# A change to a kernel

A Trainium2 kernel in Tile for eight cores. Each change is traced through the code before it is run; then its result is given, and at the end why.

## The inputs

From the reference program:

~~~python
kernel_name = 'mk_macaron_d1_jaxref_r8_55cd96'
~~~

The reference program's inputs, by name, type and shape, before any split over the cores:

~~~text
L0_attn_x: bfloat16 [8, 512, 128]
L0_attn_w_qkv: bfloat16 [3072, 128]
L0_attn_w_fproj: bfloat16 [64, 32]
L0_attn_b_fproj: bfloat16 [64]
L0_attn_w_out: bfloat16 [128, 1024]
L0_attn_b_out: bfloat16 [128]
L0_ffn_gate_w: bfloat16 [8, 128]
L0_ffn_we_gate: bfloat16 [8, 128, 128]
L0_ffn_we_up: bfloat16 [8, 128, 128]
L0_ffn_we_down: bfloat16 [8, 128, 128]
L0_ffn_ws_gate: bfloat16 [256, 128]
L0_ffn_ws_up: bfloat16 [256, 128]
L0_ffn_ws_down: bfloat16 [128, 256]
~~~

## The kernel

This version passes the check below.

~~~python
import math
from contextlib import ExitStack
import numpy as np
import concourse.bass as bass
import concourse.tile as tile
from concourse import mybir
FP32 = mybir.dt.float32
BF16 = mybir.dt.bfloat16
FP16 = mybir.dt.float16
ACT = mybir.ActivationFunctionType
ALU = mybir.AluOpType
AX = mybir.AxisListType
ENG = mybir.EngineType
T = 4
H = 16
E = 8
CAP = math.ceil(1.25 * 4096 * 2 / 8)
def input_shard_spec():
    eight = ("core_a", "core_b", "hbm")
    return {
        "L0_attn_x": (eight, None, None),
        "L0_attn_w_qkv": (eight, None),
        "L0_attn_w_out": (None, eight),
        "L0_ffn_we_gate": (eight, None, None),
        "L0_ffn_we_up": (eight, None, None),
        "L0_ffn_we_down": (eight, None, None),
    }
def _tables():
    n, d = 512, 64
    freqs = np.float32(10000.0) ** (-np.arange(0, d, 2, dtype=np.float32) / np.float32(d))
    pos = np.arange(n, dtype=np.float32)
    ang = (pos[:, None] * freqs).astype(np.float32)
    sin = np.repeat(np.sin(ang), 2, axis=-1)
    cos = np.repeat(np.cos(ang), 2, axis=-1)
    ff = np.arange(1, 17, dtype=np.float32)
    pf = (pos[:, None] * ff).astype(np.float32)
    four = np.concatenate([np.sin(pf), np.cos(pf)], axis=-1)
    perm = np.array([4 * (j % 128) + j // 128 for j in range(n)])
    cosT = np.tile(cos[perm].T, (2, 1))
    sinT = np.tile(sin[perm].T, (2, 1))
    fourT = np.concatenate([four[perm].T, np.ones((1, n))], axis=0)
    return cosT.astype(np.float16), sinT.astype(np.float16), fourT.astype(np.float16)
def kernel(tc, ins, outs):
    nc = tc.nc
    out = outs[0]
    import ml_dtypes
    x = ins["L0_attn_x"]
    groups = [list(range(8))]
    cosT, sinT, fourT = _tables()
    lt_np = np.zeros((64, 128), np.float16)
    for c in range(8):
        lt_np[8 * c : 8 * c + c] = 1.0
    rope_d = nc.inline_tensor(np.concatenate([cosT, sinT], axis=1), "rope")
    four_d = nc.inline_tensor(fourT, "four")
    lt_d = nc.inline_tensor(lt_np, "ltm")
    pid = nc.sync.partition_id()
    with ExitStack() as st:
        cp = st.enter_context(tc.tile_pool(name="const", bufs=1))
        wp = st.enter_context(tc.tile_pool(name="work", bufs=2))
        ps = st.enter_context(tc.tile_pool(name="ps", bufs=2, space=bass.MemoryType.PSUM))
        st.enter_context(
            tc.manual_schedule(engines={ENG.PE, ENG.Activation, ENG.DVE, ENG.Pool, ENG.SP})
        )
        def bankA(shape, dt=FP32, name="a"):
            return ps.tile(shape, dt, tag="A", name=name)
        def bankB(shape, dt=FP32, name="b"):
            return ps.tile(shape, dt, tag="B", name=name)
        def bankC(shape, dt=FP32, name="c"):
            return ps.tile(shape, dt, tag="C", name=name)
        mm = nc.tensor.matmul
        warm = cp.tile([128, 512], BF16, name="warm")
        nc.vector.memset(warm[:], 0.0)
        xb = cp.tile([128, T, 128], BF16, name="xb")
        nc.sync.dma_start(out=xb[:], in_=x[0, :, :].rearrange("(p t) d -> p t d", t=T))
        nc.scalar.preload_act_table_set("natural_log_exp_and_others")
        id32 = cp.tile([128, 128], FP32, name="id32_sb")
        nc.gpsimd.memset(id32[:], 0.0)
        nc.gpsimd.affine_select(
            out=id32[:], in_=id32[:], compare_op=ALU.not_equal, fill=1.0, base=0, pattern=[[-1, 128]], channel_multiplier=1
        )
        idb = cp.tile([128, 128], BF16, name="idb")
        nc.vector.tensor_copy(idb[:], id32[:])
        ident = idb[:]
        id16 = cp.tile([128, 128], FP16, name="id16")
        nc.vector.tensor_copy(id16[:], id32[:])
        ident16 = id16[:]
        ones16t = cp.tile([128, 128], FP16, name="ones16t")
        nc.vector.memset(ones16t[:], 1.0)
        ones16 = ones16t[:]
        tri = cp.tile([128, 128], FP16, name="tri_sb")
        nc.gpsimd.affine_select(
            out=tri[:], in_=ones16, compare_op=ALU.is_gt, fill=0.0, base=0, pattern=[[1, 128]], channel_multiplier=-1
        )
        tris = tri[:]
        def load_rows(name, n, eng):
            t = cp.tile([128, n, 128], BF16, name="raw_" + name)
            src = ins["L0_ffn_" + name]
            ap = src[:, :] if len(src.shape) == 2 else src[:, :, :].rearrange("e i h -> (e i) h")
            eng.dma_start(out=t[:], in_=ap.rearrange("(p n) h -> p n h", n=n))
            return t
        r_weg = load_rows("we_gate", 1, nc.sync)
        r_weu = load_rows("we_up", 1, nc.sync)
        r_wsg = load_rows("ws_gate", 2, nc.sync)
        r_wsu = load_rows("ws_up", 2, nc.sync)
        r_wed = load_rows("we_down", 1, nc.sync)
        r_wo = cp.tile([128, 128], BF16, name="raw_wo")
        nc.sync.dma_start(out=r_wo[:], in_=ins["L0_attn_w_out"][:, :])
        gw = cp.tile([8, 128], BF16, name="gw")
        nc.sync.dma_start(out=gw[:], in_=ins["L0_ffn_gate_w"][:, :])
        r_qkv = cp.tile([128, 3, 128], BF16, name="raw_qkv")
        nc.sync.dma_start(out=r_qkv[:], in_=ins["L0_attn_w_qkv"][:, :].rearrange("(n p) h -> p n h", p=128))
        r_wsd = cp.tile([128, 256], BF16, name="raw_wsd")
        nc.sync.dma_start(out=r_wsd[:], in_=ins["L0_ffn_ws_down"][:, :])
        ltc = cp.tile([8, 128], FP16, name="ltc")
        nc.sync.dma_start(out=ltc[:], in_=lt_d[bass.ds(pid * 8, 8), :])
        rope = cp.tile([128, 1024], FP16, name="rope_sb")
        nc.sync.dma_start(out=rope[:], in_=rope_d[:, :])
        four = cp.tile([33, 512], FP16, name="four_sb")
        nc.sync.dma_start(out=four[:], in_=four_d[:, :])
        wf = cp.tile([128, 33], BF16, name="wf")
        for k in range(2):
            nc.sync.dma_start(out=wf[k * 64 : (k + 1) * 64, 0:32], in_=ins["L0_attn_w_fproj"][:, :])
            nc.sync.dma_start(out=wf[k * 64 : (k + 1) * 64, 32:33], in_=ins["L0_attn_b_fproj"][:].unsqueeze(1))
        bo = cp.tile([128, 128], BF16, name="bo")
        nc.sync.dma_start(out=bo[:], in_=ins["L0_attn_b_out"][:].unsqueeze(0).to_broadcast([128, 128]))
        V = cp.tile([128, T, H, 65], BF16, name="V")
        nc.gpsimd.memset(V[:, :, :, 64:65], 1.0)
        eps = cp.tile([128, 1], FP32, name="eps")
        nc.gpsimd.memset(eps[:], 1e-5)
        def pe_warm(n):
            pw = bankB([128, 512], name="pw")
            for _ in range(n):
                mm(pw[:], warm[:, 0:128], warm[:], start=True, stop=True)
        def rsqrt(dst, var):
            n = var.shape[-1]
            ve = wp.tile([128, n], FP32, tag="ve%d" % n, bufs=4, name="ve")
            nc.scalar.activation(ve[:], var, ACT.Ln, bias=eps[:])
            nc.scalar.activation(dst, ve[:], ACT.Exp, scale=-0.5)
        class LnRouter:
            def __init__(self, srcs, name):
                self.srcs = srcs
                mv = self.mv = wp.tile([128, T, 2], FP32, tag="mv", name="mv")
                s6 = wp.tile([128, T, 6], FP32, tag="s6r", name="s6r")
                for t in range(T):
                    nc.vector.bn_stats(s6[:, t, :], srcs[t])
                for t in range(T):
                    nc.vector.bn_aggr(mv[:, t, :], s6[:, t, :])
                self.rstd = wp.tile([128, T], FP32, tag="rstd", name="rstd")
                rsqrt(self.rstd[:], mv[:, :, 1])
                self.xn = [wp.tile([128, 128], FP32, tag="xn%d" % t, name="xn") for t in range(T)]
                self.x16 = cp.tile([128, 512], FP16, name="x16_" + name)
                self.xlo = cp.tile([128, 512], FP16, name="xlo_" + name)
                self.pt = {}
            def bias(self):
                self.nb = wp.tile([128, T], FP32, tag="nb", name="nb")
                nc.vector.scalar_tensor_tensor(self.nb[:], self.mv[:, :, 0], -1.0, self.rstd[:], ALU.mult, ALU.mult)
            def norm(self, t, act=False, eng=nc.vector):
                if act:
                    nc.scalar.activation(
                        self.xn[t][:], self.srcs[t], ACT.Identity, scale=self.rstd[:, t : t + 1], bias=self.nb[:, t : t + 1]
                    )
                else:
                    eng.tensor_scalar(
                        self.xn[t][:], self.srcs[t], self.mv[:, t, 0:1], self.rstd[:, t : t + 1], ALU.subtract, ALU.mult
                    )
            def turn(self, k):
                pt = self.pt[k] = bankC([128, 2, 128], name="ptx")
                for j in range(2):
                    nc.tensor.transpose(pt[:, j, :], self.xn[2 * k + j][:], id32[:])
            def high(self, k, act=False):
                sl = slice(k * 256, (k + 1) * 256)
                flat = self.pt[k][:].rearrange("p t d -> p (t d)")
                (nc.scalar.copy if act else nc.vector.tensor_copy)(self.x16[:, sl], flat)
            def low(self, k):
                sl = slice(k * 256, (k + 1) * 256)
                flat = self.pt[k][:].rearrange("p t d -> p (t d)")
                nc.vector.tensor_tensor(self.xlo[:, sl], flat, self.x16[:, sl], ALU.subtract)
        class W:
            pass
        w = W()
        class Router:
            def __init__(self, x16, xlo, name):
                self.name = name
                pl = self.pl = bankC([128, T, 8], name="pl")
                for t in range(T):
                    sl = slice(t * 128, (t + 1) * 128)
                    mm(pl[:, t, :], x16[:, sl], w.gate[:], start=True, stop=False)
                    mm(pl[:, t, :], xlo[:, sl], w.gate[:], start=False, stop=True)
            def choose(self):
                self.choose_a()
                self.choose_b()
            def choose_a(self):
                lg = self.lg = wp.tile([128, T, 8], FP32, tag="lg", name="lg")
                nc.vector.tensor_copy(lg[:], self.pl[:])
                self.mx = mx = wp.tile([128, T, 8], FP32, tag="mx", name="mx")
                for t in range(T):
                    nc.vector.max(mx[:, t, :], lg[:, t, :])
            def choose_b(self):
                lg, mx = self.lg, self.mx
                mask = self.mask = wp.tile([128, T, 8], FP16, tag="mask", name="mask")
                nc.vector.tensor_tensor(mask[:], lg[:], mx[:, :, 1:2].to_broadcast([128, T, 8]), ALU.is_ge)
                pre = self.pre = wp.tile([128, T + 1, 8], FP16, tag="pre", name="pre")
                with nc.allow_low_precision("small integers"):
                    nc.vector.reduce_sum(pre[:, T, :], mask[:].rearrange("p t e -> p e t"), axis=AX.X)
                nc.gpsimd.memset(pre[:, 0, :], 0.0)
            def count(self):
                self.pc = bankC([1, 8], name="pc")
                mm(self.pc[:], ones16[:, 0:1], self.pre[:, T, :], start=True, stop=True)
            def share(self):
                mine = cp.tile([1, 8], FP16, name="mine_" + self.name)
                nc.vector.tensor_copy(mine[:], self.pc[:])
                every = self.every = cp.tile([8, 8], FP16, name="every_" + self.name)
                with tc.collective(replica_groups=groups, shared_outs=[every[:]], sems=1) as cc:
                    (recv,) = cc.sems
                    cc.remote_dma_broadcast_einops(every[:], mine[:], remote_sem=recv, repeat="R p f -> S (R p) f")
                    cc.wait_inc(recv, 16, acquire=[every[:]])
            def prefix(self):
                for t in range(T - 1):
                    nc.gpsimd.tensor_tensor(self.pre[:, t + 1, :], self.pre[:, t, :], self.mask[:, t, :], ALU.add)
            def weights(self):
                s12 = wp.tile([128, T, 1], FP32, tag="s12", name="s12")
                nc.vector.tensor_tensor(s12[:], self.mx[:, :, 0:1], self.mx[:, :, 1:2], ALU.add)
                z = wp.tile([128, T, 8], FP32, tag="z", name="z")
                nc.vector.scalar_tensor_tensor(
                    z[:], self.lg[:], 2.0, s12[:].to_broadcast([128, T, 8]), ALU.mult, ALU.subtract
                )
                th = self.th = wp.tile([128, T, 8], FP32, tag="th", name="th")
                nc.scalar.activation(th[:], z[:], ACT.Tanh, scale=0.5)
            def weights2(self):
                w2 = wp.tile([128, T, 8], FP32, tag="w2", name="w2")
                nc.gpsimd.tensor_scalar(w2[:], self.th[:], 0.5, 0.5, ALU.mult, ALU.add)
                self.comb = wp.tile([128, T, 8], FP32, tag="comb", name="comb")
                nc.gpsimd.tensor_tensor(self.comb[:], w2[:], self.mask[:], ALU.mult)
            def positions(self):
                pp = self.pp = bankC([128, T, 8], name="pp")
                bc = lambda a, n: a.unsqueeze(1).to_broadcast([n, T, 8])
                mm(pp[:], tris, bc(self.pre[:, T, :], 128), start=True, stop=False)
                mm(pp[:], ident16, self.pre[:, 0:T, :], start=False, stop=False)
                mm(pp[:], ltc[:], bc(self.every[:], 8), start=False, stop=True)
                self.ck = wp.tile([128, T, 8], FP32, tag="ck", name="ck")
                nc.vector.scalar_tensor_tensor(self.ck[:], pp[:], float(CAP), self.comb[:], ALU.is_lt, ALU.mult)
        gl = {}
        def glu_mm(j, x16):
            if j < 3 or j % 2 == 0:
                gu = bankA([128, 2, 512], name="gu")
                pg, pu = gu[:, 0, :], gu[:, 1, :]
            else:
                pg, pu = bankB([128, 512], name="pg")[:], bankC([128, 512], name="pu")[:]
            wg = w.sg[:, j, :] if j < 2 else wex[:, j - 2, 0, :]
            wu = w.su[:, j, :] if j < 2 else wex[:, j - 2, 1, :]
            mm(pg, wg, x16[:], start=True, stop=True)
            mm(pu, wu, x16[:], start=True, stop=True)
            gl[j] = (pg, pu)
        def glu_silu(j, pool=False):
            pg, pu = gl[j]
            sg = wp.tile([128, 512], FP16, tag="sg", bufs=4, name="sg")
            nc.scalar.activation(sg[:], pg, ACT.Silu)
            if pool:
                u = wp.tile([128, 512], FP16, tag="u", name="u")
                nc.scalar.copy(u[:], pu)
                pu = u[:]
            gl[j] = (sg, pu)
        def glu_h(j, hs, pool=False):
            sg, pu = gl[j]
            h = wp.tile([128, 512], FP16, tag="h%d" % j, bufs=1, name="h")
            (nc.gpsimd if pool else nc.vector).tensor_tensor(h[:], pu, sg[:], ALU.mult)
            hs[j] = h
        def glu(j, x16, hs, pool=False):
            glu_mm(j, x16)
            glu_silu(j, pool)
            glu_h(j, hs, pool)
        def down_mm(t, hs):
            sl = slice(t * 128, (t + 1) * 128)
            eo = [bankB([128, 4, 128], name="eo"), bankC([128, 4, 128], name="eo")]
            for e in range(8):
                mm(eo[e // 4][:, e % 4, :], hs[2 + e][:, sl], dwo[:, e, 0, :], start=True, stop=True)
            return eo
        def down_scale(t, eo, ck, act):
            sc = [wp.tile([128, 4, 128], FP16, tag="sc%d" % k, name="sc") for k in range(2)]
            for k in range(2):
                if k == 1 and act:
                    for e in range(4):
                        nc.scalar.mul(sc[1][:, e, :], eo[1][:, e, :], ck[:, t, 4 + e : 5 + e])
                else:
                    sl = slice(4 * k, 4 * k + 4)
                    nc.vector.tensor_tensor(
                        sc[k][:], eo[k][:], ck[:, t, sl].unsqueeze(2).to_broadcast([128, 4, 128]), ALU.mult
                    )
            return sc
        def down_shared(t, hs, resid):
            sl = slice(t * 128, (t + 1) * 128)
            py = bankA([128, 128], name="py")
            for j in range(2):
                mm(py[:], hs[j][:, sl], w.sd[:, j, :], start=(j == 0), stop=False)
            if resid is not None:
                mm(py[:], ident, resid, start=False, stop=False)
            return py
        def down_acc(py, sc):
            for e in range(8):
                mm(py[:], ident, sc[e // 4][:, e % 4, :], start=False, stop=(e == 7))
        w.gate = cp.tile([128, 8], BF16, name="T_gate")
        w.sg = cp.tile([128, 2, 128], BF16, name="T_sg")
        w.su = cp.tile([128, 2, 128], BF16, name="T_su")
        w.sd = cp.tile([128, 2, 128], BF16, name="T_sd")
        exmine = cp.tile([128, 2, 128], BF16, name="exmine")
        dwomine = cp.tile([128, 2, 128], BF16, name="dwomine")
        wmine = cp.tile([128, 6, 128], BF16, name="wmine")
        wex = cp.tile([128, 8, 2, 128], BF16, name="wex")
        dwo = cp.tile([128, 8, 2, 128], BF16, name="dwo")
        wall = cp.tile([128, 8, 6, 128], BF16, name="wall")
        def turn(*srcs):
            pt = bankB([128, len(srcs), 128], BF16, name="pt")
            for j, a in enumerate(srcs):
                nc.tensor.transpose(pt[:, j, :], a, ident)
            return pt
        def t_attn():
            pt = turn(*(r_qkv[:, j, :] for j in range(3)))
            nc.vector.tensor_copy(wmine[:, 0:3, :], pt[:])
            rv = wmine[:, 3:6, :].rearrange("p c (h i) -> p c h i", h=2)
            sv = wmine[:, 0:3, :].rearrange("p c (h i two) -> p c h i two", h=2, two=2)
            nc.gpsimd.tensor_scalar(rv[:, :, :, 0:32], sv[:, :, :, :, 1], -1.0, 0.0, ALU.mult, ALU.add)
            nc.gpsimd.tensor_copy(rv[:, :, :, 32:64], sv[:, :, :, :, 0])
        def share(dst, src):
            with tc.collective(replica_groups=groups, shared_outs=[dst[:]], sems=1) as cc:
                (recv,) = cc.sems
                cc.remote_dma_broadcast_einops(
                    dst[:].rearrange("p r c d -> p r (c d)"), src[:].rearrange("p c d -> p (c d)"),
                    remote_sem=recv, repeat="R p f -> S p R f",
                )
                cc.wait_inc(recv, 16, acquire=[dst[:]])
        def block(g):
            return wall[:, g // 3, g % 3, :]
        def rblock(g):
            return wall[:, g // 3, 3 + g % 3, :]
        pe_warm(5)
        pex = turn(r_weg[:, 0, :], r_weu[:, 0, :])
        nc.scalar.copy(exmine[:], pex[:])
        share(wex, exmine)
        pts = turn(r_wsg[:, 0, :], r_wsg[:, 1, :], r_wsu[:, 0, :], r_wsu[:, 1, :])
        l0 = LnRouter([xb[:, t, :] for t in range(T)], "f1")
        nc.scalar.preload_act_table(ACT.Silu)
        l0.norm(0)
        l0.norm(1)
        l0.norm(3, eng=nc.gpsimd)
        l0.norm(2)
        l0.turn(0)
        l0.turn(1)
        nc.vector.tensor_copy(w.sg[:], pts[:, 0:2, :])
        nc.scalar.copy(w.su[:], pts[:, 2:4, :])
        l0.high(0)
        l0.high(1, True)
        pdo = turn(r_wed[:, 0, :], r_wo[:])
        nc.scalar.mul(dwomine[:, 0, :], pdo[:, 0, :], 0.5)
        nc.scalar.copy(dwomine[:, 1, :], pdo[:, 1, :])
        l0.low(0)
        l0.low(1)
        x16, xlo = l0.x16, l0.xlo
        hs = {}
        glu_mm(0, x16)
        glu_silu(0)
        share(dwo, dwomine)
        pg = bankC([128, 8], BF16, name="pg")
        nc.tensor.transpose(pg[:], gw[:], ident[0:8, 0:8])
        nc.scalar.copy(w.gate[:], pg[:])
        glu_mm(1, x16)
        glu_h(0, hs)
        glu_silu(1)
        r1 = Router(x16, xlo, "f1")
        glu_mm(2, x16)
        r1.choose_a()
        glu_silu(2)
        glu_h(1, hs)
        r1.choose_b()
        glu_mm(3, x16)
        r1.count()
        glu_silu(3)
        glu_h(2, hs)
        r1.share()
        t_attn()
        share(wall, wmine)
        glu_h(3, hs)
        glu_mm(4, x16)
        glu_silu(4)
        glu_h(4, hs)
        glu_mm(5, x16)
        glu_silu(5)
        r1.weights()
        glu_h(5, hs)
        r1.prefix()
        r1.weights2()
        glu_mm(6, x16)
        glu_silu(6)
        glu_h(6, hs)
        psd = turn(*(r_wsd[:].rearrange("p (q j) -> p j q", j=2)[:, j, :] for j in range(2)))
        nc.vector.tensor_scalar(w.sd[:], psd[:], 0.5, None, ALU.mult)
        glu_mm(7, x16)
        glu_silu(7)
        glu_h(7, hs)
        glu_mm(8, x16)
        glu_silu(8)
        glu_h(8, hs)
        r1.positions()
        pf = bankB([33, 128], BF16, name="pf")
        nc.tensor.transpose(pf[:], wf[:], ident)
        wfT = cp.tile([33, 128], BF16, name="wfT")
        nc.scalar.copy(wfT[:], pf[:])
        glu_mm(9, x16)
        glu_silu(9)
        glu_h(9, hs)
        nc.scalar.preload_act_table_set("natural_log_exp_and_others")
        fenc = cp.tile([128, 512], FP16, name="fenc")
        pfe = bankA([128, 512], name="pfe")
        mm(pfe[:], wfT[:], four[:], start=True, stop=True)
        nc.scalar.copy(fenc[:], pfe[:])
        x1 = cp.tile([128, T, 128], FP32, name="x1")
        xa = cp.tile([128, T, 128], FP16, name="xa")
        xaT = cp.tile([128, 512], FP16, name="xaT")
        mv1 = cp.tile([128, T, 2], FP32, name="mv1")
        rstd1 = cp.tile([128, T], FP32, name="rstd1")
        def ln1_a(t, py):
            nc.scalar.copy(x1[:, t, :], py[:])
            s6 = wp.tile([128, 6], FP32, tag="s6", bufs=4, name="s6")
            nc.vector.bn_stats(s6[:], x1[:, t, :])
            nc.vector.bn_aggr(mv1[:, t, :], s6[:])
        def ln1_b(t, n):
            rsqrt(rstd1[:, t : t + n], mv1[:, t : t + n, 1])
            for k in range(t, t + n):
                nc.vector.tensor_scalar(
                    xa[:, k, :], x1[:, k, :], mv1[:, k, 0:1], rstd1[:, k : k + 1], ALU.subtract, ALU.mult
                )
        def ln1_c(t):
            pt = bankB([128, 128], FP16, name="ptn")
            nc.tensor.transpose(pt[:], xa[:, t, :], ident16)
            nc.scalar.copy(xaT[:, t * 128 : (t + 1) * 128], pt[:])
        pvs = {}
        def proj_v(t):
            pv = pvs[t] = bankA([128, 2, 512], name="pv")
            for k in range(2):
                for b in range(4):
                    mm(pv[:, k, b * 128 : (b + 1) * 128], xaT[:, t * 128 : (t + 1) * 128], block(16 + 4 * k + b), start=True, stop=True)
        def copy_v(t):
            nc.scalar.copy(V[:, t, :, 0:64], pvs[t][:].rearrange("p k (h d) -> p (k h) d", d=64))
        ck = r1.ck
        eo0 = down_mm(0, hs)
        eo1 = down_mm(1, hs)
        sc0 = down_scale(0, eo0, ck, False)
        py0 = down_shared(0, hs, xb[:, 0, :])
        down_acc(py0, sc0)
        sc1 = down_scale(1, eo1, ck, True)
        eo2 = down_mm(2, hs)
        py1 = down_shared(1, hs, xb[:, 1, :])
        down_acc(py1, sc1)
        sc2 = down_scale(2, eo2, ck, False)
        ln1_a(0, py0)
        eo3 = down_mm(3, hs)
        py2 = down_shared(2, hs, xb[:, 2, :])
        down_acc(py2, sc2)
        ln1_a(1, py1)
        sc3 = down_scale(3, eo3, ck, True)
        ln1_b(0, 2)
        ln1_a(2, py2)
        ln1_c(0)
        ln1_c(1)
        ln1_b(2, 1)
        py3 = down_shared(3, hs, xb[:, 3, :])
        down_acc(py3, sc3)
        ln1_a(3, py3)
        ln1_b(3, 1)
        proj_v(0)
        ln1_c(2)
        ln1_c(3)
        attnT = cp.tile([128, 8, 512], FP16, name="attnT")
        recs = cp.tile([128, H, T], FP32, name="recs")
        rot = {}
        def proj_mm(c, which):
            g = c + (8 if which == 0 else 0)
            p1 = bankB([128, 512], name="p1")
            mm(p1[:], block(g), xaT[:], start=True, stop=True)
            p2 = bankB([128, 512], name="p2")
            mm(p2[:], rblock(g), xaT[:], start=True, stop=True)
            return p1, p2
        def rope_mul(p, k):
            t = wp.tile([128, 512], FP16, tag="t%d" % k, bufs=3, name="t")
            nc.vector.tensor_tensor(t[:], p[k][:], rope[:, 512 * k : 512 * k + 512], ALU.mult)
            return t
        def proj(c, which):
            p = proj_mm(c, which)
            return rope_mul(p, 0), rope_mul(p, 1)
        def rope_f(tt, eng):
            t1f = wp.tile([128, 512], FP16, tag="t1f", bufs=3, name="t1f")
            eng.tensor_tensor(t1f[:], tt[0][:], fenc[:], ALU.add)
            return t1f, tt[1]
        def rope_add(c, which, tt, eng):
            r = wp.tile([128, 512], FP16, tag="r%d" % which, bufs=3, name="r")
            eng.tensor_tensor(r[:], tt[0][:], tt[1][:], ALU.add)
            rot[c, which] = r
        Ps = {}
        def scores(c, kt, shift=None):
            S = bankA([128, 2, 512], name="S")
            kr, qr = rot[c, 0], rot[c, 1]
            for h2 in range(2):
                rows = slice(h2 * 64, (h2 + 1) * 64)
                mm(S[:, h2, :], kr[rows, kt * 128 : (kt + 1) * 128], qr[rows, :], start=True, stop=shift is None)
                if shift is not None:
                    mm(S[:, h2, :], shift[0][:], shift[1][:, h2, :], start=False, stop=True)
            if kt == 0:
                Ps[c] = wp.tile([128, T, 2, 512], BF16, tag="P", name="P")
            return S
        def expo(c, kt, S):
            nc.scalar.activation(Ps[c][:, kt, :, :], S[:], ACT.Exp, scale=0.125)
        aos = {}
        pos = {}
        def pv(c, h2, kts=range(T)):
            hh = 2 * c + h2
            if 0 in kts:
                pos[c, h2] = bankC([128, T, 65], name="po")
            po = pos[c, h2]
            for kt in kts:
                for qt in range(T):
                    mm(
                        po[:, qt, :], Ps[c][:, kt, h2, qt * 128 : (qt + 1) * 128], V[:, kt, hh, :],
                        start=(kt == 0 and qt == 0), stop=(kt == T - 1), skip_group_check=True,
                    )
        def recip(c, h2):
            nc.vector.reciprocal(recs[:, 2 * c + h2, :], pos[c, h2][:, :, 64])
        def norm(c, h2):
            if h2 == 0:
                aos[c] = wp.tile([128, T, 128], FP16, tag="ao", name="ao")
            nc.vector.tensor_tensor(
                aos[c][:, :, h2 * 64 : (h2 + 1) * 64], pos[c, h2][:, :, 0:64],
                recs[:, 2 * c + h2, :].unsqueeze(2).to_broadcast([128, T, 64]), ALU.mult,
            )
        backs = {}
        def back_T(c):
            pt = (bankC if c < 6 else bankA)([128, T, 128], FP16, name="pt")
            for t in range(T):
                nc.tensor.transpose(pt[:, t, :], aos[c][:, t, :], ident16)
            backs[c] = pt
        def back_copy(c):
            nc.vector.tensor_copy(attnT[:, c, :], backs[c][:].rearrange("p t d -> p (t d)"))
        pyo = []
        x1b = cp.tile([128, T, 128], FP32, name="x1b")
        def out_init(k):
            pyo.append(bankB([128, 2, 128], name="pyo"))
            for t in range(2):
                mm(pyo[k][:, t, :], id32[:], x1b[:, 2 * k + t, :], start=(t == 0), stop=False, skip_group_check=True)
        def oproj(k, stop=False):
            for t in range(T):
                mm(
                    pyo[t // 2][:, t % 2, :], attnT[:, k, t * 128 : (t + 1) * 128], dwo[:, k, 1, :],
                    start=False, stop=stop, skip_group_check=True,
                )
        def row_max(c):
            kr, qr = rot[c, 0], rot[c, 1]
            nm = wp.tile([128, 2 * T], FP32, tag="nm", name="nm")
            for h2 in range(2):
                rows = slice(h2 * 64, (h2 + 1) * 64)
                for qt in range(T):
                    pm = bankC([128, 512], name="pm")
                    mm(pm[:], qr[rows, qt * 128 : (qt + 1) * 128], kr[rows, :], start=True, stop=True)
                    nc.vector.reduce_max(nm[:, T * h2 + qt : T * h2 + qt + 1], pm[:], axis=AX.X)
            nc.vector.tensor_scalar(nm[:], nm[:], -1.0, None, ALU.mult)
            pr = bankA([1, 2, 512], name="pr")
            for k in range(2 * T):
                nc.tensor.transpose(pr[:, k // T, (k % T) * 128 : (k % T + 1) * 128], nm[:, k : k + 1], id32[:])
            row = wp.tile([1, 2, 512], FP32, tag="nmr", name="nmr")
            nc.vector.tensor_copy(row[:], pr[:])
            return row
        def safe_attention():
            nc.scalar.preload_act_table_set("natural_log_exp_and_others")
            one = wp.tile([1, 128], FP32, tag="one", name="one")
            nc.vector.memset(one[:], 1.0)
            pos.clear()
            pyo.clear()
            for c in range(8):
                for which in range(2):
                    rope_add(c, which, rope_f(proj(c, which), nc.vector), nc.vector)
                row = row_max(c)
                for kt in range(T):
                    expo(c, kt, scores(c, kt, (one, row)))
                for h2 in range(2):
                    pv(c, h2)
                    recip(c, h2)
                    norm(c, h2)
                back_T(c)
                back_copy(c)
            for k in range(2):
                out_init(k)
            for k in range(8):
                oproj(k, k == 7)
        tk = proj(0, 0)
        copy_v(0)
        tk = rope_f(tk, nc.gpsimd)
        proj_v(1)
        copy_v(1)
        tq = proj(0, 1)
        rope_add(0, 0, tk, nc.vector)
        tq = rope_f(tq, nc.vector)
        rope_add(0, 1, tq, nc.vector)
        proj_v(2)
        copy_v(2)
        tk = proj(1, 0)
        proj_v(3)
        copy_v(3)
        S = scores(0, 0)
        tk = rope_f(tk, nc.gpsimd)
        rope_add(1, 0, tk, nc.gpsimd)
        nc.gpsimd.tensor_tensor(x1b[:], x1[:], bo[:].unsqueeze(1).to_broadcast([128, T, 128]), ALU.add)
        for c in range(8):
            expo(c, 0, S)
            S = scores(c, 1)
            expo(c, 1, S)
            if c == 0:
                tq = proj(1, 1)
                tq = rope_f(tq, nc.gpsimd)
            else:
                if c > 1:
                    back_T(c - 2)
                pv(c - 1, 0)
                recip(c - 1, 0)
                if c > 1:
                    back_copy(c - 2)
                norm(c - 1, 0)
            if c == 7:
                oproj(1)
            S = scores(c, 2)
            expo(c, 2, S)
            if c < 6:
                p = proj_mm(c + 2, 0)
                t1 = rope_mul(p, 0)
                if c < 7:
                    rope_add(c + 1, 1, tq, nc.vector)
                tk = (t1, rope_mul(p, 1))
                tk = rope_f(tk, nc.gpsimd)
                rope_add(c + 2, 0, tk, nc.gpsimd)
            elif c < 7:
                rope_add(c + 1, 1, tq, nc.vector)
                out_init(0)
            else:
                oproj(2)
                oproj(3)
            S = scores(c, 3)
            expo(c, 3, S)
            if c > 0:
                pv(c - 1, 1)
                recip(c - 1, 1)
                norm(c - 1, 1)
            if c < 7:
                S = scores(c + 1, 0)
            if c < 6:
                p = proj_mm(c + 2, 1)
                t1 = rope_mul(p, 0)
                tq = (t1, rope_mul(p, 1))
                tq = rope_f(tq, nc.gpsimd)
            elif c < 7:
                out_init(1)
                oproj(0)
            if c == 7:
                oproj(4)
                back_T(6)
                back_copy(6)
                pv(7, 0, (0, 1, 2))
                pv(7, 1, (0, 1, 2))
                oproj(5)
                oproj(6)
        pv(7, 0, (3,))
        recip(7, 0)
        pv(7, 1, (3,))
        recip(7, 1)
        aos[7] = wp.tile([128, T, 128], FP16, tag="ao", name="ao")
        for k in range(2):
            sl = slice(2 * k, 2 * k + 2)
            for h2 in range(2):
                nc.vector.tensor_tensor(
                    aos[7][:, sl, h2 * 64 : (h2 + 1) * 64], pos[7, h2][:, sl, 0:64],
                    recs[:, 14 + h2, sl].unsqueeze(2).to_broadcast([128, 2, 64]), ALU.mult,
                )
            pt = bankA([128, 2, 128], FP16, name="pt")
            for j in range(2):
                nc.tensor.transpose(pt[:, j, :], aos[7][:, 2 * k + j, :], ident16)
            nc.scalar.copy(attnT[:, 7, k * 256 : (k + 1) * 256], pt[:].rearrange("p t d -> p (t d)"))
            for t in range(2 * k, 2 * k + 2):
                mm(
                    pyo[k][:, t % 2, :], attnT[:, 7, t * 128 : (t + 1) * 128], dwo[:, 7, 1, :],
                    start=False, stop=True, skip_group_check=True,
                )
        clip = cp.tile([128, H * T], FP32, name="clip")
        bad = cp.tile([128, H * T], FP32, name="bad")
        badrow = cp.tile([128, 1], FP16, name="badrow")
        badmine = cp.tile([1, 1], FP16, name="badmine")
        badall = cp.tile([8, 1], FP16, name="badall")
        rflat = recs[:].rearrange("p h t -> p (h t)")
        def flag_rows():
            nc.gpsimd.tensor_scalar(clip[:], rflat, 1e-30, 1e30, ALU.max, ALU.min)
            nc.vector.tensor_tensor(bad[:], clip[:], rflat, ALU.not_equal)
            nc.vector.reduce_max(badrow[:], bad[:], axis=AX.X)
            pbad = bankC([1, 1], name="pbad")
            mm(pbad[:], badrow[:], ones16[:, 0:1], start=True, stop=True)
            nc.vector.tensor_copy(badmine[:], pbad[:])
        def flag_share():
            with tc.collective(replica_groups=groups, shared_outs=[badall[:]], sems=1) as cc:
                (recv,) = cc.sems
                cc.remote_dma_broadcast_einops(badall[:], badmine[:], remote_sem=recv, repeat="R p f -> S (R p) f")
                cc.wait_inc(recv, 16, acquire=[badall[:]])
        def ffn2(pyo, first):
            x2 = cp.tile([128, T, 128], FP32, name="x2")
            l2 = LnRouter([pyo[t // 2][:, t % 2, :] for t in range(T)], "f2")
            l2.bias()
            l2.norm(0)
            l2.norm(1)
            l2.norm(2, True)
            l2.norm(3, True)
            nc.scalar.preload_act_table(ACT.Silu)
            l2.turn(0)
            l2.turn(1)
            for k in range(2):
                l2.high(k)
            for k in range(2):
                l2.low(k)
            x16, xlo = l2.x16, l2.xlo
            hs = {}
            glu_mm(0, x16)
            glu_silu(0)
            r2 = Router(x16, xlo, "f2")
            glu_mm(1, x16)
            glu_silu(1)
            r2.choose()
            r2.count()
            glu_h(0, hs)
            r2.share()
            glu_h(1, hs)
            for k in range(2):
                nc.scalar.copy(x2[:, 2 * k : 2 * k + 2, :], pyo[k][:])
            glu(2, x16, hs)
            r2.prefix()
            r2.weights()
            if first:
                flag_rows()
                flag_share()
            glu(3, x16, hs, True)
            r2.weights2()
            glu(4, x16, hs)
            glu(5, x16, hs)
            glu(6, x16, hs, True)
            r2.positions()
            glu(7, x16, hs)
            glu(8, x16, hs)
            glu(9, x16, hs)
            ck = r2.ck
            res = [cp.tile([128, 2, 128], BF16, name="res%d" % k) for k in range(2)]
            gath = [cp.tile([128, 8, 256], BF16, name="gath%d" % k) for k in range(2)]
            def final(t, py):
                nc.vector.tensor_tensor(res[t // 2][:, t % 2, :], py[:], x2[:, t, :], ALU.add)
            def gather(k):
                with tc.collective(replica_groups=groups, shared_outs=[gath[k][:]], sems=1) as cc:
                    (recv,) = cc.sems
                    cc.remote_dma_broadcast_einops(
                        gath[k][:], res[k][:].rearrange("p t d -> p (t d)"), remote_sem=recv, repeat="R p f -> S p R f"
                    )
                    cc.wait_inc(recv, 16, acquire=[gath[k][:]])
                nc.sync.dma_start(
                    out=out[:, :, :].rearrange("r (p t) d -> p r t d", t=T)[:, :, 2 * k : 2 * k + 2, :],
                    in_=gath[k][:].rearrange("p r (t d) -> p r t d", t=2),
                )
            eo0 = down_mm(0, hs)
            eo1 = down_mm(1, hs)
            sc0 = down_scale(0, eo0, ck, False)
            py0 = down_shared(0, hs, None)
            down_acc(py0, sc0)
            sc1 = down_scale(1, eo1, ck, True)
            eo2 = down_mm(2, hs)
            py1 = down_shared(1, hs, None)
            down_acc(py1, sc1)
            final(0, py0)
            sc2 = down_scale(2, eo2, ck, False)
            final(1, py1)
            gather(0)
            eo3 = down_mm(3, hs)
            py2 = down_shared(2, hs, None)
            down_acc(py2, sc2)
            sc3 = down_scale(3, eo3, ck, True)
            final(2, py2)
            py3 = down_shared(3, hs, None)
            down_acc(py3, sc3)
            final(3, py3)
            gather(1)
            return r2
        r2 = ffn2(pyo, True)
        pflag = bankC([1, 1], name="pflag")
        mm(pflag[:], ones16[0:8, 0:1], badall[:], start=True, stop=True)
        flag = cp.tile([1, 1], mybir.dt.int32, name="flag")
        nc.vector.tensor_copy(flag[:], pflag[:])
        fv = nc.values_load(flag[0:1, 0:1], min_val=0, max_val=1 << 20)
        with tc.If(fv > 0):
            safe_attention()
            ffn2(pyo, False)
~~~

## The check

Each version is built for the chip and then run in the instruction-level simulator with its race detector on. The run must end, and the outputs must be finite and agree with the reference within bounds. A version can fail by a data race, a semaphore race, a deadlock, NaN or inf, wrong values, a read of memory that it has not written, or a refusal by the build. The simulator fills memory that was never written with NaN and refuses most reads of bytes that still belong to an earlier tile. Tile gives a tile its slot at its first write; tiles of one tag take their slots in the order in which the code first writes them, while other ready work may be reordered; a deadlock over slots is found when the kernel is built. The race detector takes semaphore waits and drains, with what follows from them, as order. Queue order serves between TensorE's matmuls and transposes, except in the row-tile case below; on another engine it does not order a compute instruction's write after an earlier compute instruction's read, whatever the distance. It also counts as data races, when nothing orders them, two engines on one PSUM bank and 32-partition quadrant, reads included; two matmuls from different row tiles of one tiling mode into one bank and quadrant; and two Pool instructions in which different Q7 cores both read or both write the same 16 partitions, the cores being counted from each operand's start partition. A wait on an engine's compute instruction covers its earlier compute instructions. Most reads of SBUF or PSUM bytes last written under another tensor's name are refused, padding included.

## Change 1, to the kernel above

~~~diff
--- before.py
+++ after.py
@@ -102,11 +102,11 @@
         r_weu = load_rows("we_up", 1, nc.sync)
         r_wsg = load_rows("ws_gate", 2, nc.sync)
         r_wsu = load_rows("ws_up", 2, nc.sync)
+        gw = cp.tile([8, 128], BF16, name="gw")
+        nc.sync.dma_start(out=gw[:], in_=ins["L0_ffn_gate_w"][:, :])
         r_wed = load_rows("we_down", 1, nc.sync)
         r_wo = cp.tile([128, 128], BF16, name="raw_wo")
         nc.sync.dma_start(out=r_wo[:], in_=ins["L0_attn_w_out"][:, :])
-        gw = cp.tile([8, 128], BF16, name="gw")
-        nc.sync.dma_start(out=gw[:], in_=ins["L0_ffn_gate_w"][:, :])
         r_qkv = cp.tile([128, 3, 128], BF16, name="raw_qkv")
         nc.sync.dma_start(out=r_qkv[:], in_=ins["L0_attn_w_qkv"][:, :].rearrange("(n p) h -> p n h", p=128))
         r_wsd = cp.tile([128, 256], BF16, name="raw_wsd")
@@ -127,8 +127,8 @@
         nc.gpsimd.memset(V[:, :, :, 64:65], 1.0)
         eps = cp.tile([128, 1], FP32, name="eps")
         nc.gpsimd.memset(eps[:], 1e-5)
+        pw = bankA([128, 512], name="pw")
         def pe_warm(n):
-            pw = bankB([128, 512], name="pw")
             for _ in range(n):
                 mm(pw[:], warm[:, 0:128], warm[:], start=True, stop=True)
         def rsqrt(dst, var):
@@ -339,49 +339,51 @@
         pts = turn(r_wsg[:, 0, :], r_wsg[:, 1, :], r_wsu[:, 0, :], r_wsu[:, 1, :])
         l0 = LnRouter([xb[:, t, :] for t in range(T)], "f1")
         nc.scalar.preload_act_table(ACT.Silu)
+        pe_warm(2)
         l0.norm(0)
         l0.norm(1)
         l0.norm(3, eng=nc.gpsimd)
         l0.norm(2)
         l0.turn(0)
+        pg = bankB([128, 8], BF16, name="pg")
+        nc.tensor.transpose(pg[:], gw[:], ident[0:8, 0:8])
         l0.turn(1)
+        pe_warm(1)
         nc.vector.tensor_copy(w.sg[:], pts[:, 0:2, :])
         nc.scalar.copy(w.su[:], pts[:, 2:4, :])
+        nc.scalar.copy(w.gate[:], pg[:])
         l0.high(0)
         l0.high(1, True)
+        l0.low(0)
+        l0.low(1)
         pdo = turn(r_wed[:, 0, :], r_wo[:])
         nc.scalar.mul(dwomine[:, 0, :], pdo[:, 0, :], 0.5)
         nc.scalar.copy(dwomine[:, 1, :], pdo[:, 1, :])
-        l0.low(0)
-        l0.low(1)
         x16, xlo = l0.x16, l0.xlo
         hs = {}
         glu_mm(0, x16)
         glu_silu(0)
-        share(dwo, dwomine)
-        pg = bankC([128, 8], BF16, name="pg")
-        nc.tensor.transpose(pg[:], gw[:], ident[0:8, 0:8])
-        nc.scalar.copy(w.gate[:], pg[:])
+        r1 = Router(x16, xlo, "f1")
         glu_mm(1, x16)
+        r1.choose_a()
         glu_h(0, hs)
         glu_silu(1)
-        r1 = Router(x16, xlo, "f1")
+        r1.choose_b()
+        share(dwo, dwomine)
         glu_mm(2, x16)
-        r1.choose_a()
+        r1.count()
         glu_silu(2)
         glu_h(1, hs)
-        r1.choose_b()
+        r1.share()
         glu_mm(3, x16)
-        r1.count()
+        t_attn()
+        share(wall, wmine)
         glu_silu(3)
         glu_h(2, hs)
-        r1.share()
-        t_attn()
-        share(wall, wmine)
+        glu_mm(4, x16)
+        glu_silu(4, True)
         glu_h(3, hs)
-        glu_mm(4, x16)
-        glu_silu(4)
-        glu_h(4, hs)
+        glu_h(4, hs, True)
         glu_mm(5, x16)
         glu_silu(5)
         r1.weights()
@@ -389,13 +391,13 @@
         r1.prefix()
         r1.weights2()
         glu_mm(6, x16)
-        glu_silu(6)
-        glu_h(6, hs)
+        glu_silu(6, True)
+        glu_h(6, hs, True)
         psd = turn(*(r_wsd[:].rearrange("p (q j) -> p j q", j=2)[:, j, :] for j in range(2)))
-        nc.vector.tensor_scalar(w.sd[:], psd[:], 0.5, None, ALU.mult)
         glu_mm(7, x16)
         glu_silu(7)
         glu_h(7, hs)
+        nc.vector.tensor_scalar(w.sd[:], psd[:], 0.5, None, ALU.mult)
         glu_mm(8, x16)
         glu_silu(8)
         glu_h(8, hs)
@@ -418,16 +420,17 @@
         mv1 = cp.tile([128, T, 2], FP32, name="mv1")
         rstd1 = cp.tile([128, T], FP32, name="rstd1")
         def ln1_a(t, py):
+            s6 = wp.tile([128, 6], FP32, tag="s6", bufs=4, name="s6")
+            nc.vector.bn_stats(s6[:], py[:])
+            nc.vector.bn_aggr(mv1[:, t, :], s6[:])
+        def ln1_r(t, n):
+            rsqrt(rstd1[:, t : t + n], mv1[:, t : t + n, 1])
+        def ln1_x(t, py):
             nc.scalar.copy(x1[:, t, :], py[:])
-            s6 = wp.tile([128, 6], FP32, tag="s6", bufs=4, name="s6")
-            nc.vector.bn_stats(s6[:], x1[:, t, :])
-            nc.vector.bn_aggr(mv1[:, t, :], s6[:])
-        def ln1_b(t, n):
-            rsqrt(rstd1[:, t : t + n], mv1[:, t : t + n, 1])
-            for k in range(t, t + n):
-                nc.vector.tensor_scalar(
-                    xa[:, k, :], x1[:, k, :], mv1[:, k, 0:1], rstd1[:, k : k + 1], ALU.subtract, ALU.mult
-                )
+        def ln1_n(k, src):
+            nc.vector.tensor_scalar(
+                xa[:, k, :], src, mv1[:, k, 0:1], rstd1[:, k : k + 1], ALU.subtract, ALU.mult
+            )
         def ln1_c(t):
             pt = bankB([128, 128], FP16, name="ptn")
             nc.tensor.transpose(pt[:], xa[:, t, :], ident16)
@@ -450,24 +453,32 @@
         eo2 = down_mm(2, hs)
         py1 = down_shared(1, hs, xb[:, 1, :])
         down_acc(py1, sc1)
+        ln1_a(0, py0)
+        ln1_x(0, py0)
         sc2 = down_scale(2, eo2, ck, False)
-        ln1_a(0, py0)
+        ln1_a(1, py1)
+        ln1_x(1, py1)
         eo3 = down_mm(3, hs)
         py2 = down_shared(2, hs, xb[:, 2, :])
         down_acc(py2, sc2)
-        ln1_a(1, py1)
+        ln1_r(0, 2)
         sc3 = down_scale(3, eo3, ck, True)
-        ln1_b(0, 2)
+        ln1_n(0, x1[:, 0, :])
+        ln1_n(1, x1[:, 1, :])
         ln1_a(2, py2)
+        ln1_r(2, 1)
+        ln1_x(2, py2)
+        py3 = down_shared(3, hs, xb[:, 3, :])
+        down_acc(py3, sc3)
         ln1_c(0)
         ln1_c(1)
-        ln1_b(2, 1)
-        py3 = down_shared(3, hs, xb[:, 3, :])
-        down_acc(py3, sc3)
+        ln1_n(2, x1[:, 2, :])
         ln1_a(3, py3)
-        ln1_b(3, 1)
+        ln1_r(3, 1)
+        ln1_n(3, py3[:])
         proj_v(0)
         ln1_c(2)
+        ln1_x(3, py3)
         ln1_c(3)
         attnT = cp.tile([128, 8, 512], FP16, name="attnT")
         recs = cp.tile([128, H, T], FP32, name="recs")
~~~

### Trace

1. Diff, in order.
 - `gw` and its DMA move ahead of `we_down`.
 - `pw` moves from tag B inside `pe_warm` to one tag A tile outside it.
 - `pe_warm(2)` and `pe_warm(1)` are new.
 - Gate transpose `pg` moves from tag C to tag B, earlier. `w.gate` copy and `l0.low` move up.
 - `Router`, `choose_a`, `choose_b`, `count`, `share` move one GLU step earlier. `share(dwo, ...)` moves after `choose_b`.
 - `glu_mm(4)` precedes `glu_h(3)`. GLUs 4 and 6 go through `u` and Pool.
 - The `w.sd` scaling moves after `glu_h(7)`.
 - `ln1_a`/`ln1_b` split into `ln1_a`, `ln1_r`, `ln1_x`, `ln1_n`. Statistics read `py`, and `ln1_n(3, py3[:])` reads PSUM.
 - The calls around `down_*` are reordered.

2. PSUM size. Tag A's largest tile is `[128, 2, 512]` FP32, 4096 bytes, two banks, times 2 slots = 4 banks. B and C take 2 each. The total is 8. `pw` is 2048 bytes and fits in an A slot.

3. Could the outliving `pw` block tag A? First writes run `pw`, gu0, gu1, gu2, gu4, gu6, gu8. `pw` takes A0 at `pe_warm(5)`, gu0 takes A1, and gu1 needs A0. The last access of `pw` is `pe_warm(1)`, ahead of `glu_mm(0)`. No engine reads `pw`, so its release hangs only on PE matmuls already issued. gu2 needs gu0 free, and `glu_h(0, hs)` stands before `glu_mm(2, x16)`. gu4 needs gu1, and `glu_h(1, hs)` stands before it. gu6 needs gu2, with `glu_h(2, hs)` earlier. gu8 needs gu4, whose readers are now the two ACT instructions of `glu_silu(4, True)`. No cycle exists.

4. Tag B start: pex B0, pts B1, `pg` B0, pdo B1. `pg` needs `nc.scalar.copy(exmine[:], pex[:])`, issued before. pdo needs the `w.sg` copy on DVE and the `w.su` copy on ACT, both printed above pdo's transposes. Do those copies wait for something behind pdo on PE? DVE before `w.sg` has, among others, bn_stats, bn_aggr and norms 0, 1, 2, and the norms need `mv` and `rstd` besides `xb`. ACT has Ln, Exp, then `w.su`. Neither waits on pdo.

5. Later tag B: pg3 (GLU 3), `t_attn`'s pt, pg5, psd, pg7, pf. pg3 takes the gate tile's slot after its copy. pt takes pdo's after the two `dwomine` operations. pg5 needs pg3, read only by `glu_silu(3)`, which precedes `glu_mm(5)`. psd needs pt, copied in `t_attn`. pg7 needs pg5, read by `glu_silu(5)`. Does the delayed `w.sd` read of psd jam this? When pg7 is written, psd holds one slot and pg5's is free. The next tile, pf, needs pg7's or psd's slot, and `glu_silu(7)` and `nc.vector.tensor_scalar(w.sd[:], psd[:], ...)` both precede it. Two slots suffice.

6. Tag C: ptx0, ptx1, pl, pc, pu3, pu5, pu7, pp. pl needs `low(0)`, which needs `high(0)`; both are above. pc needs `low(1)`, whose input `high(1, True)` is on ACT after the `w.gate` copy. That copy waits on a transpose of `gw`, a DMA with no dependency. pu3 needs pl, read by `choose_a`. pu5 needs pc, read by the `mine` copy. pu7 needs pu3, read by `glu_h(3)`. pp needs pu5, read by `glu_h(5)`. All stand earlier in code.

7. Gate data. `w.gate` is written by ACT before `Router` reads it, under the same name. `gw` has 8 partitions and the output is `[128, 8]` BF16, an even count of 2-byte elements, so each pair fills an aligned word as the Trainium skill's PSUM page requires of a transpose. Could the transpose with K=8 meet another row tile in its bank? Before it in B0 are pex's transposes, separated by ACT's read; after it, pg3 waits for the copy of `w.gate`. Ordered both ways.

8. Router order. PE: pl matmuls, gu1, gu2, pc. DVE: `choose_a` needs pl, then `glu_h(0)`, then `choose_b` writes `mask` and `pre[:, T, :]`, then pc's matmul reads it. PE waits for DVE, and DVE waits only for pl and silu 0. The collectives keep their order on every core: wex, dwo, every, wall. `dwomine` is written long before `share(dwo, dwomine)`, and `dwo` is first read in `down_mm`.

9. Pool GLUs. Does Pool touch PSUM in `glu_h(4, hs, True)`? `glu_silu(4, True)` copies `pu` to `u`, FP16 in SBUF, and stores `pu = u[:]`. Both inputs and `h` are SBUF, so the PSUM ban for GpSimd is respected. The pair for 6 is equally flagged. Tag `u` existed already in the later FFN, with 2 slots, and gets two uses here. All operands start at partition 0, so the Q7 core split coincides. `sg` has 4 slots: silu 8 reuses that of 4, released by Pool's multiply, which waits only on ACT work already issued and earlier Pool work. Earlier Pool work includes the `t_attn` operations and any collective work, none needing silu 8.

10. `w.sd` is first read by `down_shared(0, ...)`, long after its write. The factor 0.5 is unchanged.

11. LN1 data. `ln1_a` reads `py` with bn_stats from PSUM, a VectorE-readable memory, with one PSUM input. `ln1_n(0)`, `(1)` and `(2)` read `x1` after `ln1_x` of the same index. `ln1_n(3, py3[:])` reads the FP32 sum directly, the same value as `x1`. `rstd1` columns: `ln1_r(0, 2)` covers 0 and 1, `ln1_r(2, 1)` covers 2, `ln1_r(3, 1)` covers 3. `x1[:, 3, :]` is written by `ln1_x(3, py3)` before `x1b` reads it.

12. Can DVE and ACT collide on a `py` bank? `ln1_a` (DVE) and `ln1_x` (ACT) read one bank, and so do `ln1_n(3)` and `ln1_x(3)`. The PSUM page counts even two reads as a collision, but both are accesses of one tile, which Tile orders by bank across engines. Closed.

13. Tag A in the tail: py0, py1, py2, py3, pv0, pv1. py2 needs `ln1_a(0)` and `ln1_x(0)`, now above `down_shared(2, ...)`. py3 needs those of 1, above. pv0 needs py2, finished by `ln1_x(2, py2)`. pv1 needs py3, finished by `ln1_x(3, py3)`, which ACT reaches after ptn2's copy. That copy needs `xa[:, 2]`, ready. Tag B: ptn0 needs eo2, read by sc2; ptn1 needs eo3, read by sc3; both earlier. `down_acc(py3, sc3)` now precedes ptn0 on PE, and sc3 waits on neither.

14. Weighing. The riskiest accesses are DVE and ACT sharing `py3`, closed by same-bank ordering, and the long-lived `pw`, closed because its last matmul precedes `glu_mm(0)`. No value changes beyond an FP16 rounding of `u` in two experts. A pass is forecast.

Verdict before the run: it passes the check (chance of passing: 90 in 100).

### Result

The version passed the check.

## Why change 1 passed

A near version deadlocked:

~~~text
concourse.bass_interp.DeadlockException: Deadlock detected!
Tile pv_551 (needed by I-552, InstMatmult from kernel.py::443) is waiting for a slot of tag 'A' of pool 'ps' (bufs=2); all of that tag's slots are held by pv_542, py_516.
If the tiles on a line above must be live at the same time, raise bufs= for their tag or give some of them another tag.
Core 0, ins I-553, InstMatmult from kernel.py::443 deadlocked waiting for instruction I-552, InstMatmult from kernel.py::443 to start in instruction I-553
Core 0, ins I-554, InstMatmult from kernel.py::443 deadlocked waiting for instruction I-552, InstMatmult from kernel.py::443 to start in instruction I-554
[cut]
~~~

From that version to this one:

~~~diff
--- before.py
+++ after.py
@@ -478,8 +478,7 @@
         ln1_n(3, py3[:])
         proj_v(0)
-        proj_v(1)
         ln1_c(2)
+        ln1_x(3, py3)
         ln1_c(3)
-        ln1_x(3, py3)
         attnT = cp.tile([128, 8, 512], FP16, name="attnT")
         recs = cp.tile([128, H, T], FP32, name="recs")
@@ -604,4 +603,5 @@
         copy_v(0)
         tk = rope_f(tk, nc.gpsimd)
+        proj_v(1)
         copy_v(1)
         tq = proj(0, 1)
~~~

The tightest place is tag `A` of pool `ps`, which has two slots, at the LN1 tail. Its last tiles run py2, py3, then the `pv` tiles of `proj_v(0)` and `proj_v(1)`. The second `pv` needs py3's slot, whose last ACT reader is `ln1_x(3, py3)`.

Here `proj_v(1)` comes after `copy_v(0)`. On TensorE the transposes of `ln1_c(2)` and `ln1_c(3)` therefore stand ahead of it. ACT can finish the copy of `ln1_c(2)`, then `ln1_x(3, py3)`, and py3 is free before `proj_v(1)` writes.

The near version put `proj_v(1)` directly after `proj_v(0)` and `ln1_x(3, py3)` after `ln1_c(3)`. TensorE stopped at `proj_v(1)`, ACT waited for the transposes behind it, and `ln1_x(3, py3)` never ran. The message says so: pv_551 waits for tag 'A', held by pv_542 and py_516. The first is the tile of `proj_v(0)`. The second is py3: counting one number per tile and per instruction in code order, from py3 at 516, reaches the tile of `proj_v(0)` at 542.

The code and the message give the rule: a tile's slot frees only after its last access, here its last reader, and that access must not depend on work queued behind the waiting write. By the code, moving `ln1_x` alone to its place here would still leave the copy of `ln1_c(2)` ahead of it on ACT (not run).

On a chip. No chip run of this version is shown, and a pass in the simulator leaves that open.

The trace in hindsight. The forecast was right. Step 13 decided it: it gave pv1 the slot of py3, named `ln1_x(3, py3)` as what frees it, and placed that behind ptn2's copy on ACT, whose input is ready. That is the cycle the near version closed. The pass settles for the simulator the doubts of steps 3 and 5, the long-lived `pw` and the late `w.sd` read, and that of step 12, the PSUM bank shared by DVE and ACT. Step 9 rightly found nothing in the earlier Pool work that waits for silu 8.

To carry over. When a PSUM read is split off or a matmul group is moved in a kernel with fixed engine order, find for each new tile the last access, mostly the last reader, of the tile whose slot it takes, and check that nothing ahead of that access on its engine waits for work queued behind the new write.
